# A change to a kernel

A Trainium2 kernel in raw Bass. Each change is traced through the code before it is run; then its result is given, and at the end why.

## The inputs

The reference program's inputs, by name, type and shape:

~~~text
L0_attn_x: float32 [1, 2048, 128]
L0_attn_Wq: float32 [128, 1024]
L0_attn_bq: float32 [1024]
L0_attn_Wk: float32 [128, 1024]
L0_attn_bk: float32 [1024]
L0_attn_Wv: float32 [128, 1024]
L0_attn_bv: float32 [1024]
L0_attn_Wo: float32 [1024, 128]
L0_attn_bo: float32 [128]
L0_ffn_gate_w: float32 [128, 8]
L0_ffn_w1: float32 [8, 128, 512]
L0_ffn_b1: float32 [8, 512]
L0_ffn_w2: float32 [8, 512, 128]
L0_ffn_b2: float32 [8, 128]
~~~

## The kernel

This version passes the check below. Parts that the changes do not touch are left out, as marked.

~~~python
import math
from contextlib import ExitStack
import numpy as np
import concourse.bass as bass
from concourse import mybir
ALU = mybir.AluOpType
ACT = mybir.ActivationFunctionType
F32 = mybir.dt.float32
F32R = mybir.dt.float32r
U32 = mybir.dt.uint32
P = 128
T, D = 2048, 128
H, DH = 16, 64
HD = H * DH
E, F = 8, 512
EPS = 1e-5
DEN_MIN = 1e-6
NC = T // P
SC = 4
NS = NC // SC
ST = SC * P
NP = H // 2
VW = DH + 1
CS = 2 * VW
GH = 4
NG = H // GH
FB = F // P
EJ = 2
QK_JOBS = 2 * NP
# ... lines 30 to 35 stand in the diff
STATS_AFTER, NORM_AFTER, NORMED_AFTER, YLOW_AFTER, BEST_AFTER = 1, 2, 3, 5, 6
STEPS = EJ * NS
AHEAD = 4
def step(n):
    return n % STEPS // NS, n % NS
def moe_block(nc, x, Wq, bq, Wk, bk, Wv, bv, Wo, bo, gate_w, w1, b1, w2, b2,
              c_rot, c_pair, c_ident, c_iota, out, rows):
    with ExitStack() as ctx:
        def sb(name, shape, dt=F32):
            return ctx.enter_context(nc.sbuf_tensor(name, shape, dt))
        def sem(name):
            return ctx.enter_context(nc.semaphore(name))
        ps = ctx.enter_context(nc.psum_tensor("ps", [P, 8, 512], F32))
        x_sb = sb("x_sb", [P, NC + SC, D])
        w_hi = [sb(f"w_hi{k}", [P, HD], F32R) for k in range(3)]
        w_lo = [sb(f"w_lo{k}", [P, HD], F32R) for k in range(3)]
        wo_sb = sb("wo_sb", [P, NP, D])
        gate_sb = sb("gate_sb", [P, E])
        gate_hi = sb("gate_hi", [P, E], F32R)
        gate_lo = sb("gate_lo", [P, E], F32R)
        brows = sb("brows", [2 * NP + E * FB, P])
        bcols = sb("bcols", [P, 2 * NP + E * FB])
# ... lines 58 to 64 stand in the diff
        neg_half = sb("neg_half", [P, NC])
        mv = sb("mv", [P, NC + SC, 2])
        st6 = sb("st6", [P, NC, 6])
        rstd = sb("rstd", [P, NC + SC])
        veps = sb("veps", [P, NC])
# ... lines 70 to 79 stand in the diff
        on = sb("on", [P, 2, H, DH])
        oT = sb("oT", [P, 2, NP, P])
        x2 = sb("x2", [P, SC, D])
# ... lines 83 to 100 left out
        comb = sb("comb", [P, SC, E])
        combT = sb("combT", [E, SC, P])
        w1_in = sb("w1_in", [P, EJ, F])
# ... lines 104 to 110 stand in the diff
            return attn.enter_context(nc.sbuf_tensor(name, shape, F32))
        qT = sb_attn("qT", [P, NP, ST])
# ... lines 113 to 119 stand in the diff
        hT_hi = sb("hT_hi", [P, 2, FB, ST], F32R)
        hT_lo = sb("hT_lo", [P, 2, FB, ST], F32R)
        w2_hi = sb("w2_hi", [P, EJ, FB, D], F32R)
        w2_lo = sb("w2_lo", [P, EJ, FB, D], F32R)
# ... lines 124 to 129 stand in the diff
        w1_load = [sem(f"w1_load{j}") for j in range(EJ)]
        w2_load = [sem(f"w2_load{j}") for j in range(EJ)]
        comb_load = [sem(f"comb_load{j}") for j in range(EJ)]
        brow_in = sem("brow_in")
        row_in = sem("row_in")
# ... lines 135 to 151 left out
        big_ps = sem("big_ps")
        big_ok = sem("big_ok")
        v_ps = sem("v_ps")
        v_add = sem("v_add")
        v_rot = sem("v_rot")
        kn_ps = sem("kn_ps")
        kn_ok = sem("kn_ok")
        cs_ok = sem("cs_ok")
        vone = sem("vone")
# ... lines 161 to 167 stand in the diff
        rden_ok = sem("rden_ok")
        on_ok = sem("on_ok")
        oT_ps = sem("oT_ps")
# ... lines 171 to 218 left out
        def _(sp):
            xv = x.rearrange("a (c p) d -> p (a c) d", p=P)
            sp.dma_start(x_sb[:, 0:SC, :], xv[:, 0:SC, :]).then_inc(x_in[0], 16)
# ... lines 222 to 228 stand in the diff
            for c in range(SC):
                sp.dma_start(pair[:, c, :], c_pair[:, c, :]).then_inc(pair_in[c], 16)
            sp.dma_start(bo_all[:], bo.rearrange("(a n) -> a n", a=1).broadcast_to([P, D])).then_inc(c_in, 16)
            for k in range(1, NS):
                sp.dma_start(x_sb[:, k * SC:(k + 1) * SC, :], xv[:, k * SC:(k + 1) * SC, :]).then_inc(x_in[k], 16)
            sp.dma_start(b2_sb[:], b2).then_inc(c_in, 16)
            sp.dma_start(iota[:], c_iota).then_inc(c_in, 16)
# ... lines 236 to 250 stand in the diff
            for j in range(EJ):
                sp.dma_start(comb_row[:, j, (NS - 1) * ST:], rows[j:j + 1, (NS - 1) * ST:].broadcast_to([P, ST])
                             ).then_inc(comb_load[j], 16)
            with sp.Fori(1, E // EJ) as i:
                for j in range(EJ):
                    sp.wait_ge(w1hi_ok, i * EJ + (j + 1 - EJ))
                    sp.wait_ge(w1lo_ok, i * EJ + (j + 1 - EJ))
                    sp.dma_start(w1_in[:, j, :], w1[bass.ds(i * EJ + j, 1), :, :].rearrange("e d f -> d (e f)")
                                 ).then_inc(w1_load[j], 16)
                    sp.wait_ge(w2hi_ok, i * EJ + (j + 1 - EJ))
                    sp.wait_ge(w2lo_ok, i * EJ + (j + 1 - EJ))
                    sp.dma_start(w2_in[:, j, :, :], w2[bass.ds(i * EJ + j, 1), :, :].rearrange("e (b p) d -> p (e b) d", p=P)
                                 ).then_inc(w2_load[j], 16)
                for j in range(EJ):
                    sp.wait_ge(part_ok, i * STEPS + (j + 1 - EJ) * NS)
                    sp.dma_start(comb_row[:, j, :], rows[bass.ds(i * EJ + j, 1), :].broadcast_to([P, T])
                                 ).then_inc(comb_load[j], 16)
            ov = out.rearrange("a (c p) d -> p (a c) d", p=P)
            for k in range(NS):
                sp.wait_ge(out_ok, k + 1)
                sp.dma_start(ov[:, k * SC:(k + 1) * SC, :], acc[:, k * SC:(k + 1) * SC, :]).then_inc(stored, 16)
            sp.wait_ge(stored, 16 * NS)
        @block.gpsimd
        def _(pool):
            pool.memset(neg_half[:], -0.5).then_inc(memsets, 1)
            pool.memset(state[:], 0.0).then_inc(memsets, 1)
            pool.memset(x_sb[:, NC:, :], 0.0).then_inc(memsets, 1)
            pool.memset(mv[:, NC:, :], 0.0).then_inc(memsets, 1)
            pool.memset(rstd[:, NC:], 0.0).then_inc(memsets, 1)
# ... lines 280 to 284 left out
            def normalise(i, c):
# ... lines 286 to 288 left out
                pool.tensor_tensor(on[:, c % 2, :, :], tcs[:, c % 2, :, 0:DH],
                                   rden[:, c % 2, :, None].broadcast_to([P, H, DH]), ALU.mult
                                   ).then_inc(on_ok, 1)
            def tail(i):
                pool.wait_ge(var2, i + 1)
                pool.tensor_tensor(rstd2[:], veps2[:], neg_half[:, 0:SC], ALU.pow).then_inc(rstd2_ok, 1)
                pool.wait_ge(yThi_ok, i + 1)
# ... lines 296 to 310 stand in the diff
            for j in range(EJ):
                pool.dma_start(comb_row[:, j, 0:(NS - 1) * ST], rows[j:j + 1, 0:(NS - 1) * ST]
                               .broadcast_to([P, (NS - 1) * ST])).then_inc(comb_early, 16)
            tail(NS - 1)
            def add(i, n):
                s = step(n)[1]
                pool.wait_ge(part_ok, i * STEPS + n + 1)
                pool.tensor_tensor(accT[:, s * ST:(s + 1) * ST], accT[:, s * ST:(s + 1) * ST],
                                   part[:, n % 2, :], ALU.add).then_inc(accT_ok, 1)
            pool.wait_ge(accT_zero, 1)
            for n in range(AHEAD - 1):
                add(0, n)
            with pool.Fori(0, E // EJ - 1) as i:
                for m in range(STEPS):
                    add(i, m + AHEAD - 1)
            for n in range(AHEAD - 1, NS):
                add(E // EJ - 1, n)
        @block.scalar
        def _(act):
# ... lines 330 to 334 left out
            for k in (1, 2, 0):
                act.wait_ge(wl_in[k], 16)
                act.activation(w_hi[k][:], w_in[k], ACT.Copy).then_inc(whi_ok, 1)
                if k == 1:
                    act.wait_ge(bT_ps, 1)
                    act.activation(bcols[:], ps[:, 7, 0:2 * NP + E * FB], ACT.Copy).then_inc(bT_ok, 1)
                    act.wait_ge(xT_ps, 1)
                    act.activation(xT_hi[:], ps[:, 6, :], ACT.Copy).then_inc(xThi_ok, 1)
            act.wait_ge(row_in, 16 * 3)
            act.activation(gate_hi[:], gate_sb[:], ACT.Copy).then_inc(whi_ok, 1)
            act.wait_ge(bT_ok, 1)
            def turn_out(i, c):
                for half in range(2):
                    act.wait_ge(oT_ps, i * 2 * SC + 2 * c + half + 1)
                    act.activation(oT[:, c % 2, half * 4:half * 4 + 4, :],
                                   ps[:, 6 + half, :].rearrange("p (a b) -> p a b", b=P), ACT.Copy
                                   ).then_inc(oT_ok, 1)
            def front(i, tail):
                def keys(m):
                    act.wait_ge(kn_ps, i * K_JOBS + m + 1)
                    act.activation(kn[:, m // 2, (m % 2) * 512:(m % 2) * 512 + 512], ps[:, 5, :], ACT.Copy
                                   ).then_inc(kn_ok, 1)
                for j in range(QK_JOBS):
                    if j in K_AT:
                        keys(K_AT[j])
                    dst = (kT if j < NP else qT)[:, j % NP, :]
                    col = (NP if j < NP else 0) + j % NP
                    act.wait_ge(big_ps, i * QK_JOBS + j + 1)
                    act.activation(dst, ps[:, j % 4, :], ACT.Relu, bias=bcols[:, col:col + 1]).then_inc(big_ok, 1)
                    if tail and j == OT_AT:
                        turn_out(i - 1, SC - 1)
                    if tail and j == YT_AT:
                        act.wait_ge(yT_ps, i)
                        act.activation(yT_hi[:], ps[:, 6, :], ACT.Copy).then_inc(yThi_ok, 1)
                keys(K_JOBS - 1)
            def x_turned(i):
                act.wait_ge(xT_ps, i + 1)
                act.activation(xT_hi[:], ps[:, 6, :], ACT.Copy).then_inc(xThi_ok, 1)
# ... lines 373 to 406 stand in the diff
                act.wait_ge(w1_load[j], i * 16 + 16)
                act.activation(b1_now[:, j * FB:(j + 1) * FB],
                               bcols[:, bass.ds((i * EJ + j) * FB + 2 * NP, FB)], ACT.Copy).then_inc(b1_ok, 1)
                act.activation(w1_hi[:, j, :], w1_in[:, j, :], ACT.Copy).then_inc(w1hi_ok, 1)
            def w2_high(i, j):
                act.wait_ge(w2_load[j], i * 16 + 16)
                act.activation(w2_hi[:, j, :, :], w2_in[:, j, :, :], ACT.Copy).then_inc(w2hi_ok, 1)
            def hidden(i, n, blocks=range(FB)):
# ... lines 415 to 417 left out
                for b in blocks:
                    act.wait_ge(h_ps, (i * STEPS + n) * FB + b + 1)
                    if n > 0:
                        act.wait_ge(hlo_ok, (i * STEPS + n - 1) * FB + b + 1)
                    act.activation(hT[:, b, :], ps[:, b, :], ACT.Gelu,
                                   bias=b1_now[:, j * FB + b:j * FB + b + 1]).then_inc(h_ok, 1)
                    if b >= 2:
                        odd = 1 if b == 2 else 3
                        if n >= 2 and b == 2:
                            act.wait_ge(y_ps, i * STEPS + n - 1)
# ... lines 428 to 434 stand in the diff
            turn_out(NS - 1, SC - 1)
            w1_high(0, 1)
# ... lines 437 to 439 left out
            act.activation(yT_hi[:], ps[:, 6, :], ACT.Copy).then_inc(yThi_ok, 1)
            w2_high(0, 1)
            act.wait_ge(gap_ok, NS)
            act.activation(th[:], gap[:], ACT.Tanh, scale=0.5).then_inc(th_ok, 1)
            hidden(0, 3, blocks=range(0, 2))
            comb_turned(NS - 1)
            hidden(0, 3, blocks=range(2, FB))
# ... lines 447 to 457 left out
        def _(dve):
            def norm1_stats(k):
# ... lines 460 to 468 left out
                dve.tensor_scalar(veps[:, k * SC:(k + 1) * SC], mv[:, k * SC:(k + 1) * SC, 1], EPS, None, ALU.add
                                  ).then_inc(var1, 1)
            def normed(i):
                for c in range(SC):
                    dve.tensor_scalar(xh[:, c, :], x_sb[:, bass.ds(i * SC + c, 1), :].rearrange("p a d -> p (a d)"),
                                      mv[:, bass.ds(i * SC + c, 1), 0], rstd[:, bass.ds(i * SC + c, 1)],
                                      ALU.subtract, ALU.mult).then_inc(xh_ok, 1)
# ... lines 476 to 478 left out
            def angles(i):
                dve.tensor_copy(cs4[:], rot[:, :, bass.ds(i * SC, SC)]).then_inc(cs_ok, 1)
            def x_low(i):
                dve.wait_ge(xThi_ok, i + 1)
                dve.tensor_tensor(xT_lo[:], ps[:, 6, :], f32(xT_hi[:]), ALU.subtract).then_inc(xTlo_ok, 1)
            def ones_columns(i):
                dve.wait_ge(cs_ok, i + 1)
                for c in range(SC):
# ... lines 487 to 494 stand in the diff
                                  ALU.add).then_inc(v_add, 1)
                dve.wait_ge(v_add, i * V_JOBS + m + 1)
                for s in range(2):
                    last = dve.tensor_scalar(vcs[:, m // 2, (m % 2) * 8:(m % 2) * 8 + 8, s, 0:DH],
                                             vb[:, m % 2, :].rearrange("p (h d) -> p h d", d=DH),
                                             cs4[:, s, m // 2:m // 2 + 1], None, ALU.mult)
                last.then_inc(v_rot, 1)
            def front(i, tail):
                angles(i)
                ones_columns(i)
                for m in range(V_JOBS):
                    if m == V_JOBS - 1:
                        if not tail:
                            dve.wait_ge(c_in, 16 * 4)
# ... lines 509 to 515 stand in the diff
                        dve.tensor_tensor(gate_lo[:], gate_sb[:], f32(gate_hi[:]), ALU.subtract).then_inc(wlo_ok, 1)
                    if tail and m == STATS_AFTER:
                        norm2_stats(i - 1)
                    if tail and m == NORM_AFTER:
                        norm2(i - 1)
                    if tail and m == NORMED_AFTER:
                        normed2(i - 1)
                    if tail and m == YLOW_AFTER:
# ... lines 524 to 560 stand in the diff
            def residual(i, c):
                dve.wait_ge(wo_ps, i * SC + c + 1)
                dve.tensor_tensor(x2[:, c, :], ps[:, 7, 0:D], x2[:, c, :], ALU.add).then_inc(x2_ok, 1)
            def norm2_stats(i):
                residual(i, SC - 1)
# ... lines 566 to 570 left out
            def norm2(i):
# ... lines 572 to 577 left out
                dve.tensor_scalar(veps2[:], mv2[:, :, 1], EPS, None, ALU.add).then_inc(var2, 1)
# ... lines 579 to 584 left out
            def y_low(i):
                dve.wait_ge(yThi_ok, i + 1)
                dve.tensor_tensor(yT_lo[:], ps[:, 6, :], f32(yT_hi[:]), ALU.subtract).then_inc(yTlo_ok, 1)
            def best_two(i):
                dve.wait_ge(lg_ps, i + 1)
                dve.tensor_copy(lg[:], ps[:, 7, 0:SC * E].rearrange("p (c e) -> p c e", e=E)).then_inc(lg_ok, 1)
# ... lines 591 to 602 left out
            def combine(i):
                dve.wait_ge(idxf_ok, i + 1)
                dve.wait_ge(th_ok, i + 1)
                dve.tensor_scalar(wts[:, 0, :], th[:], 0.5, 0.5, ALU.mult, ALU.add)
                dve.tensor_scalar(wts[:, 1, :], th[:], -0.5, 0.5, ALU.mult, ALU.add).then_inc(wts_ok, 1)
                each = [P, 2, SC, E]
                dve.tensor_tensor(hot[:], iota[:, None, None, :].broadcast_to(each),
                                  idxf[:].rearrange("p c k -> p k c")[:, :, :, None].broadcast_to(each),
# ... lines 611 to 613 left out
                dve.tensor_tensor(hot[:], hot[:], wts[:, :, :, None].broadcast_to(each), ALU.mult).then_inc(hotw_ok, 1)
                dve.wait_ge(hotw_ok, i + 1)
                dve.tensor_tensor(comb[:], hot[:, 0, :, :], hot[:, 1, :, :], ALU.add).then_inc(comb_ok, 1)
            def open_sum(i):
                dve.wait_ge(b2_ps, i + 1)
                dve.tensor_tensor(acc[:, bass.ds(i * SC, SC), :], ps[:, 6, :].rearrange("p (c d) -> p c d", d=D),
                                  x2[:], ALU.add).then_inc(acc0_ok, 1)
            def open_residual(i):
# ... lines 622 to 649 stand in the diff
            normed(0)
            low_half(1, 1)
            x_low(0)
            low_half(2, 2)
            dve.wait_ge(row_in, 16 * 3)
# ... lines 655 to 665 left out
            def w2_low(i, j):
                dve.wait_ge(w2hi_ok, i * EJ + j + 1)
                dve.tensor_tensor(w2_lo[:, j, :, :], w2_in[:, j, :, :], f32(w2_hi[:, j, :, :]), ALU.subtract
                                  ).then_inc(w2lo_ok, 1)
            def halves(i, n):
                if n >= 2:
                    dve.wait_ge(y_ps, i * STEPS + n - 1)
                def low(b):
                    dve.wait_ge(hodd_ok if b % 2 else heven_ok, (i * STEPS + n) * (FB // 2) + b // 2 + 1)
                    dve.tensor_tensor(hT_lo[:, n % 2, b, :], hT[:, b, :], f32(hT_hi[:, n % 2, b, :]), ALU.subtract
                                      ).then_inc(hlo_ok, 1)
                for b in range(0, FB, 2):
                    dve.wait_ge(h_ok, (i * STEPS + n) * FB + b + 1)
# ... lines 679 to 683 left out
            def weigh(i, n, early=False, last=False):
# ... lines 685 to 692 left out
                dve.tensor_tensor(part[:, n % 2, :], ps[:, 4 + n % 2, :], comb_row[:, j, s * ST:(s + 1) * ST],
                                  ALU.mult).then_inc(part_ok, 1)
            def add_last(k):
                dve.wait_ge(accT_ok, E * NS - NS)
                dve.wait_ge(part_ok, E * NS - NS + k + 1)
                dve.tensor_tensor(accT[:, k * ST:(k + 1) * ST], accT[:, k * ST:(k + 1) * ST],
                                  part[:, k % 2, :], ALU.add).then_inc(accT_end, 1)
            def store(k):
                dve.wait_ge(back_ps, k + 1)
                dve.tensor_tensor(acc[:, k * SC:(k + 1) * SC, :], ps[:, 6 + k % 2, :].rearrange("p (c d) -> p c d", d=D),
                                  acc[:, k * SC:(k + 1) * SC, :], ALU.add).then_inc(out_ok, 1)
            w1_low(0, 0)
            finish(NS - 1)
            dve.wait_ge(o_ps, NS * GROUPS)
# ... lines 707 to 744 left out
        def _(pe):
            mm = pe.matmul
# ... lines 747 to 755 left out
            def front(i, tail):
                pe.wait_ge(xThi_ok, i + 1)
                pe.wait_ge(xTlo_ok, i + 1)
                def block(j):
                    if j >= 4:
                        pe.wait_ge(big_ok, i * QK_JOBS + j - 3)
# ... lines 762 to 765 left out
                    split3(ps[:, j % 4, :], (w_hi[w], w_lo[w]), (xT_hi, xT_lo),
                           lambda t: t[:, b * P:(b + 1) * P], lambda t: t[:]).then_inc(big_ps, 1)
                def values(m):
                    if m >= 1:
                        pe.wait_ge(v_add, i * V_JOBS + m)
                    if not tail and m == 0:
                        pe.wait_ge(whi_ok, 2)
                        pe.wait_ge(wlo_ok, 2)
                    c, half = m // 2, m % 2
                    split3(ps[:, 4, :], (xT_hi, xT_lo), (w_hi[2], w_lo[2]),
                           lambda t: t[:, c * P:(c + 1) * P], lambda t: t[:, half * 512:half * 512 + 512]
                           ).then_inc(v_ps, 1)
                def keys(m):
                    if m == 0:
                        pe.wait_ge(big_ok, i * QK_JOBS + NP)
                    else:
                        pe.wait_ge(kn_ok, i * K_JOBS + m)
                    for q in range(4):
                        last = pe.transpose(ps[:, 5, q * P:(q + 1) * P],
                                            kT[:, (m % 2) * 4 + q, m // 2 * P:(m // 2 + 1) * P], ident[:])
# ... lines 786 to 792 stand in the diff
                    if j in V_AT:
                        values(V_AT[j])
                    if tail and j == OT_AT:
                        turn_out(i - 1, SC - 1)
                    if tail and j == WO_AT:
                        project(i - 1, SC - 1)
                    if tail and j == YT_AT:
                        turn_y(i - 1)
                    if tail and j == GATE_AT:
                        gate(i - 1)
# ... lines 803 to 855 stand in the diff
                    if half == 1 and c >= 1:
                        pe.wait_ge(x2_ok, i * SC + c)
                    for q in range(4):
                        pr = half * 4 + q
                        last = pe.transpose(ps[:, 6 + half, q * P:(q + 1) * P],
                                            on[:, c % 2, 2 * pr:2 * pr + 2, :].rearrange("p h d -> p (h d)"),
                                            ident[:])
                    last.then_inc(oT_ps, 1)
            def project(i, c):
                pe.wait_ge(oT_ok, i * 2 * SC + 2 * c + 2)
                for pr in range(NP):
                    last = mm(ps[:, 7, 0:D], oT[:, c % 2, pr, :], wo_sb[:, pr, :], start=(pr == 0), stop=(pr == NP - 1))
                last.then_inc(wo_ps, 1)
            def turn_y(i):
                pe.wait_ge(yh_ok, i + 1)
                for c in range(SC):
                    last = pe.transpose(ps[:, 6, c * P:(c + 1) * P], yh[:, c, :], ident[:])
                last.then_inc(yT_ps, 1)
            def gate(i):
                pe.wait_ge(yThi_ok, i + 1)
                pe.wait_ge(yTlo_ok, i + 1)
                for c in range(SC):
                    last = split3(ps[:, 7, c * E:(c + 1) * E], (yT_hi, yT_lo), (gate_hi, gate_lo),
                                  lambda t: t[:, c * P:(c + 1) * P], lambda t: t[:])
                last.then_inc(lg_ps, 1)
            def turn_comb(i):
                pe.wait_ge(comb_ok, i + 1)
                for c in range(SC):
                    last = pe.transpose(ps[0:E, 7, c * P:(c + 1) * P], comb[:, c, :], ident[:])
                last.then_inc(cT_ps, 1)
            def biases(i):
                pe.wait_ge(cT_ok, i + 1)
                for c in range(SC):
# ... lines 889 to 910 stand in the diff
            pe.transpose(ps[:, 7, 0:2 * NP + E * FB], brows[:], ident[0:2 * NP + E * FB, 0:2 * NP + E * FB]
                         ).then_inc(bT_ps, 1)
# ... lines 913 to 921 left out
            def hidden(i, n, first=False, blocks=range(FB)):
                j, s = step(n)
                if s == 0:
                    pe.wait_ge(w1hi_ok, i * EJ + n // NS + 1)
# ... lines 926 to 933 stand in the diff
                           lambda t: t[:, j, b * P:(b + 1) * P], lambda t: yTall[:, t, s * ST:(s + 1) * ST]
                           ).then_inc(h_ps, 1)
            def down(i, n, blocks=range(FB)):
# ... lines 937 to 942 left out
                o = ps[:, 4 + n % 2, :]
                for b in blocks:
                    pe.wait_ge(hlo_ok, (i * STEPS + n) * FB + b + 1)
                    mm(o, w2_hi[:, j, b, :], hT_hi[:, n % 2, b, :], start=(b == 0), stop=False)
                    mm(o, w2_hi[:, j, b, :], hT_lo[:, n % 2, b, :], start=False, stop=False)
                    last = mm(o, w2_lo[:, j, b, :], hT_hi[:, n % 2, b, :], start=False, stop=(b == FB - 1))
                if blocks[-1] == FB - 1:
                    last.then_inc(y_ps, 1)
            def turn_back(k):
                if k >= 2:
                    pe.wait_ge(out_ok, k - 1)
                pe.wait_ge(accT_end, k + 1)
                for c in range(SC):
# ... lines 956 to 962 stand in the diff
            pe.wait_ge(xTlo_ok, NS + 1)
            turn_out(NS - 1, SC - 1)
            hidden(0, 1)
            project(NS - 1, SC - 1)
# ... lines 967 to 972 left out
            down(0, 2, blocks=range(3, FB))
# ... lines 974 to 976 left out
            hidden(0, 3, blocks=range(2, FB))
            biases(NS - 1)
# ... lines 979 to 990 left out
            turn_back(NS - 1)
_INS = ["L0_attn_x", "L0_attn_Wq", "L0_attn_bq", "L0_attn_Wk", "L0_attn_bk", "L0_attn_Wv", "L0_attn_bv",
# ... lines 993 to 1011 stand in the diff
    out = nc.dram_tensor("out", (1, T, D), F32, kind="ExternalOutput").ap()
    rows = nc.dram_tensor("rows", (E, T), F32).ap()
    moe_block(nc, *args, out, rows)
    r = run_bass_kernel_spmd(nc, [arrays], core_ids=[0])
    return r.results[0]["out"]
~~~

## The check

Each version is built for the chip and then run in the instruction-level simulator with its race detector on. The run must end, and the outputs must be finite and agree with the reference within bounds. A version can fail by a data race, a semaphore race, a deadlock, NaN or inf, wrong values, a read of memory that it has not written, or a refusal by the build. The simulator fills memory that was never written with NaN and refuses most reads of bytes that still belong to an earlier tile.

## Change 1, to the kernel above

~~~diff
--- before.py
+++ after.py
@@ -30,6 +30,8 @@
 V_JOBS = 2 * SC
 K_JOBS = 2 * SC
 GROUPS = SC * NG
+PH = 2 * GH
+PAIRS = GROUPS // 2
 V_AT = {2 * _m + 2: _m for _m in range(V_JOBS - 1)}
 K_AT = {NP + 1 + _m: _m for _m in range(K_JOBS - 1)}
 OT_AT, WO_AT, YT_AT, GATE_AT = 3, 5, 11, 14
@@ -58,7 +60,7 @@
         bv_all = sb("bv_all", [P, HD])
         bo_all = sb("bo_all", [P, D])
         b2_sb = sb("b2_sb", [E, D])
-        rot = sb("rot", [P, 2, NC])
+        rot = sb("rot", [P, 4, NC])
         pair = sb("pair", [P, SC, P])
         ident = sb("ident", [P, P])
         iota = sb("iota", [P, E])
@@ -70,10 +72,9 @@
         xh = sb("xh", [P, SC, D])
         xT_hi = sb("xT_hi", [P, ST], F32R)
         xT_lo = sb("xT_lo", [P, ST], F32R)
-        cs4 = sb("cs4", [P, 2, SC])
-        am = sb("am", [P, 2, 2, 2 * P])
+        cs4 = sb("cs4", [P, 4, SC])
+        am = sb("am", [P, 2, 2, PH // 2, P])
         state = sb("state", [P, NP, CS])
-        tc = sb("tc", [P, 2, 2, GH // 2, VW])
         tcs = sb("tcs", [P, 2, H, VW])
         rden = sb("rden", [P, 2, H])
         dmax = sb("dmax", [P, 2, H])
@@ -104,7 +105,6 @@
         w1_hi = w_hi[0][:].rearrange("p (j f) -> p j f", j=EJ)
         w1_lo = w_lo[0][:].rearrange("p (j f) -> p j f", j=EJ)
         b1_now = sb("b1_now", [P, EJ * FB])
-        w2_in = sb("w2_in", [P, EJ, FB, D])
         acc = x_sb
         attn = ExitStack()
         def sb_attn(name, shape):
@@ -113,7 +113,8 @@
         kT = sb_attn("kT", [P, NP, ST])
         kn = sb_attn("kn", [P, SC, HD])
         w_in = [kn[:, k, :] for k in (3, 1, 2)]
-        vb = sb_attn("vb", [P, 2, HD // 2])
+        os = sb_attn("os", [P, 2, 2, 3 * CS])
+        vb = os[:].rearrange("p a r n -> p (a r n)")[:, 0:HD].rearrange("p (a n) -> p a n", a=2)
         vcs = sb_attn("vcs", [P, SC, H, 2, VW])
         attn.close()
         hT = sb("hT", [P, FB, ST])
@@ -124,6 +125,7 @@
         comb_row = sb("comb_row", [P, EJ, T])
         part = sb("part", [P, 2, ST])
         accT = sb("accT", [P, T])
+        w2_in = sb("w2_in", [P, EJ, FB, D])
         x_in = [sem(f"x_in{k}") for k in range(NS)]
         pair_in = [sem(f"pair_in{c}") for c in range(SC)]
         wl_in = [sem(f"wl_in{k}") for k in range(3)]
@@ -161,7 +163,7 @@
         sc_ps = sem("sc_ps")
         am_ok = sem("am_ok")
         o_ps = sem("o_ps")
-        tc_ok = sem("tc_ok")
+        os_ok = sem("os_ok")
         tcs_ok = sem("tcs_ok")
         st_ok = sem("st_ok")
         dmax_ok = sem("dmax_ok")
@@ -222,7 +224,7 @@
             sp.dma_start(w_in[1], Wk).then_inc(wl_in[1], 16)
             sp.dma_start(ident[:], c_ident).then_inc(brow_in, 16)
             sp.dma_start(w_in[2], Wv).then_inc(wl_in[2], 16)
-            sp.dma_start(rot[:], c_rot.rearrange("p (a c) -> p a c", a=2)).then_inc(row_in, 16)
+            sp.dma_start(rot[:], c_rot.rearrange("p (a c) -> p a c", a=4)).then_inc(row_in, 16)
             sp.dma_start(bv_all[:], bv.rearrange("(a n) -> a n", a=1).broadcast_to([P, HD])).then_inc(row_in, 16)
             sp.dma_start(gate_sb[:], gate_w).then_inc(row_in, 16)
             sp.dma_start(w_in[0], Wq).then_inc(wl_in[0], 16)
@@ -236,15 +238,20 @@
             sp.dma_start(wo_sb[:], Wo.rearrange("(b p) n -> p b n", p=P)).then_inc(c_in, 16)
             for j in range(EJ):
                 sp.dma_start(w1_in[:, j, :], w1[j]).then_inc(w1_load[j], 16)
-                sp.dma_start(w2_in[:, j, :, :], w2[j].rearrange("(b p) d -> p b d", p=P)).then_inc(w2_load[j], 16)
+            def first_w2():
+                sp.wait_ge(o_ps, NS * GROUPS)
+                sp.wait_ge(st_ok, NS * GROUPS)
+                for j in range(EJ):
+                    sp.dma_start(w2_in[:, j, :, :], w2[j].rearrange("(b p) d -> p b d", p=P)).then_inc(w2_load[j], 16)
             with sp.Fori(1, NS) as i:
                 for c in range(SC):
-                    sp.wait_ge(am_ok, i * GROUPS - GROUPS + (c + 1) * NG)
+                    sp.wait_ge(am_ok, i * PAIRS - PAIRS + (c + 1) * 2)
                     sp.dma_start(pair[:, c, :], c_pair[:, bass.ds(i * SC + c, 1), :].rearrange("p a t -> p (a t)")
                                  ).then_inc(pair_in[c], 16)
                 sp.wait_ge(cT_ok, i)
                 sp.dma_start(rows[:, bass.ds(i * ST - ST, ST)], combT[:].rearrange("e c p -> e (c p)")
                              ).then_inc(comb_out, 16)
+            first_w2()
             sp.wait_ge(cT_ok, NS)
             sp.dma_start(rows[:, (NS - 1) * ST:], combT[:].rearrange("e c p -> e (c p)")).then_inc(comb_out, 16)
             sp.wait_ge(comb_out, 16 * NS)
@@ -296,15 +303,24 @@
                 pool.tensor_copy(yTall[:, 0, bass.ds(i * ST, ST)], f32(yT_hi[:])).then_inc(yT_all, 1)
                 pool.wait_ge(yTlo_ok, i + 1)
                 pool.tensor_copy(yTall[:, 1, bass.ds(i * ST, ST)], f32(yT_lo[:])).then_inc(yT_all, 1)
+            def carry(i, n):
+                g = n % NG
+                pool.wait_ge(os_ok, i * GROUPS + n + 1)
+                pool.tensor_tensor(state[:, 2 * g:2 * g + 2, :], state[:, 2 * g:2 * g + 2, :],
+                                   os[:, n % 2, :, 2 * CS:], ALU.add).then_inc(st_ok, 1)
             for c in range(SC):
+                for n in range(c * NG, (c + 1) * NG):
+                    carry(0, n)
                 normalise(0, c)
             with pool.Fori(1, NS) as i:
                 tail(i - 1)
                 for c in range(SC):
+                    for n in range(c * NG, (c + 1) * NG):
+                        carry(i, n)
                     if c < 2:
                         pool.wait_ge(oT_ps, (i - 1) * 2 * SC + 2 * (c + SC - 1))
                     normalise(i, c)
-            pool.wait_ge(o_ps, NS * GROUPS)
+            pool.wait_ge(st_ok, NS * GROUPS)
             pool.memset(accT[:], 0.0).then_inc(accT_zero, 1)
             pool.wait_ge(comb_out, 16 * (NS - 1))
             pool.wait_ge(v_rot, NS * V_JOBS)
@@ -373,34 +389,37 @@
             def comb_turned(i):
                 act.wait_ge(cT_ps, i + 1)
                 act.activation(combT[:], ps[0:E, 7, :].rearrange("p (a b) -> p a b", b=P), ACT.Copy).then_inc(cT_ok, 1)
-            def cos_part(i, n):
-                c = n // NG
+            def out_sums(i, n):
                 act.wait_ge(o_ps, i * GROUPS + n + 1)
+                if n == 0:
+                    act.wait_ge(v_rot, i * V_JOBS + V_JOBS)
                 if n >= 2:
+                    act.wait_ge(st_ok, i * GROUPS + n - 1)
                     act.wait_ge(tcs_ok, i * GROUPS + n - 1)
-                act.activation(tc[:, n % 2, :, :, :],
-                               ps[:, 2 + 2 * (n % 2):4 + 2 * (n % 2), 0:2 * CS]
-                               .rearrange("p a (b s v) -> p a b s v", b=2, s=2)[:, :, :, 0, :],
-                               ACT.Copy, scale=cs4[:, 0, c:c + 1]).then_inc(tc_ok, 1)
+                act.activation(os[:, n % 2, :, :], ps[:, 2 + 2 * (n % 2):4 + 2 * (n % 2), 0:3 * CS],
+                               ACT.Copy).then_inc(os_ok, 1)
             def attention(i, tail):
-                for n in range(GROUPS - 1):
+                for n in range(GROUPS - 2):
                     c, g = n // NG, n % NG
                     if g == 2 and c >= 1:
                         turn_out(i, c - 1)
-                    cos_part(i, n)
+                    out_sums(i, n)
                     if tail and n == 1:
                         act.wait_ge(gap_ok, i)
                         act.activation(th[:], gap[:], ACT.Tanh, scale=0.5).then_inc(th_ok, 1)
                     if tail and n == 3:
                         comb_turned(i - 1)
-                    if n == GROUPS - 2:
-                        x_turned(i + 1)
+                turn_out(i, SC - 2)
+                x_turned(i + 1)
                 if tail:
                     act.wait_ge(comb_out, i * 16)
+            def last_pair(i):
+                out_sums(i, GROUPS - 2)
+                out_sums(i, GROUPS - 1)
             front(0, False)
             attention(0, False)
             with act.Fori(1, NS) as i:
-                cos_part(i - 1, GROUPS - 1)
+                last_pair(i - 1)
                 front(i, True)
                 attention(i, True)
             def w1_high(i, j):
@@ -428,7 +447,7 @@
                         act.wait_ge(h_ok, (i * STEPS + n) * FB + odd + 1)
                         act.activation(hT_hi[:, n % 2, odd, :], hT[:, odd, :], ACT.Copy).then_inc(hodd_ok, 1)
             w1_high(0, 0)
-            cos_part(NS - 1, GROUPS - 1)
+            last_pair(NS - 1)
             act.wait_ge(o_ps, NS * GROUPS)
             w2_high(0, 0)
             hidden(0, 0)
@@ -487,8 +506,11 @@
                     for s in range(2):
                         last = dve.tensor_copy(vcs[:, c, :, s, DH], cs4[:, s, c:c + 1].broadcast_to([P, H]))
                 last.then_inc(vone, 1)
-            def values(i, m):
+            def values(i, m, tail):
                 dve.wait_ge(v_ps, i * V_JOBS + m + 1)
+                if tail and m == 0:
+                    dve.wait_ge(st_ok, i * GROUPS)
+                    dve.wait_ge(tcs_ok, i * GROUPS)
                 if m >= 2:
                     dve.wait_ge(v_rot, i * V_JOBS + m - 1)
                 dve.tensor_tensor(vb[:, m % 2, :], ps[:, 4, :], bv_all[:, (m % 2) * 512:(m % 2) * 512 + 512],
@@ -509,7 +531,7 @@
                         masked(i, 0)
                     if not tail and 4 <= m < NS + 3:
                         norm1_stats(m - 3)
-                    values(i, m)
+                    values(i, m, tail)
                     if not tail and m == 0:
                         low_half(0, 3)
                         dve.wait_ge(whi_ok, 4)
@@ -524,37 +546,30 @@
                         y_low(i - 1)
                     if tail and m == BEST_AFTER:
                         best_two(i - 1)
-            def masked(i, n):
-                c = n // NG
-                if n % NG == 0:
+            def masked(i, p):
+                c = p // 2
+                if p % 2 == 0:
                     dve.wait_ge(pair_in[c], i * 16 + 16)
-                dve.wait_ge(sc_ps, i * GROUPS + n + 1)
-                if n >= 2:
-                    dve.wait_ge(o_ps, i * GROUPS + n - 1)
-                dve.tensor_tensor(am[:, n % 2, :, :].rearrange("p r (q t) -> p r q t", t=P),
-                                  ps[:, 0:2, 0:2 * P].rearrange("p r (q t) -> p r q t", t=P),
-                                  pair[:, c, None, None, :].broadcast_to([P, 2, 2, P]), ALU.mult).then_inc(am_ok, 1)
+                dve.wait_ge(sc_ps, i * PAIRS + p + 1)
+                if p >= 2:
+                    dve.wait_ge(o_ps, i * GROUPS + 2 * p - 2)
+                dve.tensor_tensor(am[:, p % 2, :, :, :],
+                                  ps[:, 0:2, :].rearrange("p r (q t) -> p r q t", t=P),
+                                  pair[:, c, None, None, :].broadcast_to([P, 2, PH // 2, P]), ALU.mult).then_inc(am_ok, 1)
             def taken(i, n, opening=False):
                 c, g = n // NG, n % NG
-                ob = ps[:, 2 + 2 * (n % 2):4 + 2 * (n % 2), :]
                 if g == 0 and c >= 2:
                     dve.wait_ge(on_ok, i * SC + c - 1)
-                dve.wait_ge(tc_ok, i * GROUPS + n + 1)
-                dve.tensor_tensor(state[:, 2 * g:2 * g + 2, :], ob[:, :, 2 * CS:3 * CS],
-                                  state[:, 2 * g:2 * g + 2, :], ALU.add).then_inc(st_ok, 1)
-                for r in range(2):
-                    if opening:
-                        last = dve.tensor_copy(tcs[:, c % 2, g * GH + r:(g + 1) * GH:2, :], tc[:, n % 2, r, :, :])
-                        continue
-                    last = dve.scalar_tensor_tensor(
-                        out=tcs[:, c % 2, g * GH + r:(g + 1) * GH:2, :],
-                        in0=ob[:, r, 0:2 * CS].rearrange("p (b s v) -> p b s v", b=2, s=2)[:, :, 1, :],
-                        scalar=cs4[:, 1, c:c + 1], in1=tc[:, n % 2, r, :, :],
-                        op0=ALU.mult, op1=ALU.add)
-                last.then_inc(tcs_ok, 1)
+                dve.wait_ge(os_ok, i * GROUPS + n + 1)
+                taker = tcs[:, c % 2, g * GH:(g + 1) * GH, :].rearrange("p (r b) v -> p r (b v)", r=2)
+                if opening:
+                    dve.tensor_copy(taker, os[:, n % 2, :, 0:CS]).then_inc(tcs_ok, 1)
+                else:
+                    dve.scalar_tensor_tensor(out=taker, in0=os[:, n % 2, :, CS:2 * CS], scalar=cs4[:, 2, c:c + 1],
+                                             in1=os[:, n % 2, :, 0:CS], op0=ALU.mult, op1=ALU.add).then_inc(tcs_ok, 1)
                 if g == NG - 1:
                     dve.wait_ge(tcs_ok, i * GROUPS + n + 1)
-                    dve.tensor_scalar(dmax[:, c % 2, :], tcs[:, c % 2, :, DH], DEN_MIN, None, ALU.max
+                    dve.tensor_scalar(dmax[:, c % 2, :], tcs[:, c % 2, :, DH], cs4[:, 3, c:c + 1], None, ALU.max
                                       ).then_inc(dmax_ok, 1)
                     dve.wait_ge(dmax_ok, i * SC + c + 1)
                     dve.reciprocal(rden[:, c % 2, :], dmax[:, c % 2, :]).then_inc(rden_ok, 1)
@@ -622,28 +637,29 @@
                 dve.tensor_tensor(x2[:], x_sb[:, bass.ds(i * SC, SC), :],
                                   bo_all[:, None, :].broadcast_to([P, SC, D]), ALU.add).then_inc(x2_open, 1)
             def finish(i):
+                taken(i, GROUPS - 2)
                 taken(i, GROUPS - 1)
                 residual(i, SC - 2)
             def attention(i, tail):
-                for n in range(GROUPS):
-                    if tail and n == 6:
+                for p in range(1, PAIRS):
+                    masked(i, p)
+                    if tail and p == 3:
                         open_sum(i - 1)
                         dve.wait_ge(acc0_ok, i)
-                    if n >= 1:
-                        masked(i, n)
-                        taken(i, n - 1, opening=not tail and n <= NG)
-                    if tail and n == 3:
+                    for n in (2 * p - 2, 2 * p - 1):
+                        taken(i, n, opening=not tail and n < NG)
+                    if tail and p == 1:
                         combine(i - 1)
-                    if n == 7:
+                    if p == 3:
                         open_residual(i)
-                    if n == 2 * NG:
+                    if p == 4:
                         if not tail:
                             dve.wait_ge(rstd1_ok, NS)
                         normed(i + 1)
-                    if n % NG == 1 and n > 2 * NG:
-                        if n // NG == 2:
+                    if p % 2 == 1 and p > 4:
+                        if p == 5:
                             dve.wait_ge(x2_open, i + 1)
-                        residual(i, n // NG - 2)
+                        residual(i, p // 2 - 2)
                 x_low(i + 1)
             norm1_stats(0)
             dve.wait_ge(rstd1_ok, 1)
@@ -786,7 +802,7 @@
                     last.then_inc(kn_ps, 1)
                 for j in range(QK_JOBS):
                     if tail and j == 2:
-                        pe.wait_ge(tcs_ok, i * GROUPS)
+                        pe.wait_ge(os_ok, i * GROUPS)
                     if j in K_AT:
                         keys(K_AT[j])
                     block(j)
@@ -803,53 +819,70 @@
                 scores(i, 0)
                 values(V_JOBS - 1)
                 keys(K_JOBS - 1)
-            def scores(i, n):
-                if n == 0:
+            def scores(i, p):
+                if p == 0:
                     pe.wait_ge(big_ok, i * QK_JOBS + QK_JOBS - 2)
+                c = p // 2
+                if p >= 1:
+                    pe.wait_ge(am_ok, i * PAIRS + p)
+                for b in range(PH // 2):
+                    for r in range(2):
+                        rows, of = slice(64 * r, 64 * r + 64), p % 2 * (PH // 2) + b
+                        last = mm(ps[:, r, b * P:(b + 1) * P], kT[rows, of, c * P:(c + 1) * P],
+                                  qT[rows, of, c * P:(c + 1) * P], start=True, stop=True)
+                last.then_inc(sc_ps, 1)
+            def before(i, n):
                 c, g = n // NG, n % NG
-                if n >= 1:
-                    pe.wait_ge(am_ok, i * GROUPS + n)
-                for h in range(g * GH, (g + 1) * GH):
-                    r = slice(64 * (h % 2), 64 * (h % 2) + 64)
-                    col = (h % GH) // 2 * P
-                    last = mm(ps[:, h % 2, col:col + P], kT[r, h // 2, c * P:(c + 1) * P],
-                              qT[r, h // 2, c * P:(c + 1) * P], start=True, stop=True)
-                last.then_inc(sc_ps, 1)
-            def outputs(i, n, opening=False):
-                c, g = n // NG, n % NG
-                pe.wait_ge(am_ok, i * GROUPS + n + 1)
                 if n == 0:
                     pe.wait_ge(big_ok, i * QK_JOBS + QK_JOBS)
                 if n == 1:
                     pe.wait_ge(v_add, i * V_JOBS + V_JOBS)
                     pe.wait_ge(kn_ok, i * K_JOBS + K_JOBS)
                 if n >= 2:
-                    pe.wait_ge(tcs_ok, i * GROUPS + n - 1)
-                    pe.wait_ge(st_ok, i * GROUPS + n - 1)
+                    pe.wait_ge(os_ok, i * GROUPS + n - 1)
                 if c >= 1:
                     pe.wait_ge(st_ok, i * GROUPS + n - NG + 1)
+                for q in range(2):
+                    for r in range(2):
+                        rows = slice(64 * r, 64 * r + 64)
+                        mm(ps[:, 2 + 2 * (n % 2) + r, 0:2 * CS].rearrange("p (s b v) -> p b s v", s=2, b=2)[:, q, :, :],
+                           qT[rows, 2 * g + q, c * P:(c + 1) * P],
+                           state[rows, 2 * g + q, :].rearrange("p (s v) -> p s v", s=2),
+                           start=(q == 0), stop=False, skip_group_check=True)
+            def within(i, n, opening):
+                c, g = n // NG, n % NG
+                pe.wait_ge(am_ok, i * PAIRS + n // 2 + 1)
+                if opening and n == 0:
+                    pe.wait_ge(big_ok, i * QK_JOBS + QK_JOBS)
+                if opening and n == 1:
+                    pe.wait_ge(v_add, i * V_JOBS + V_JOBS)
+                    pe.wait_ge(kn_ok, i * K_JOBS + K_JOBS)
+                if opening and n >= 2:
+                    pe.wait_ge(os_ok, i * GROUPS + n - 1)
                 if g == 0:
                     pe.wait_ge(v_rot, i * V_JOBS + 2 * c + 2)
                     pe.wait_ge(kn_ok, i * K_JOBS + 2 * c + 2)
                     pe.wait_ge(vone, i + 1)
-                vh = lambda h: vcs[:, c, h, :, :].rearrange("p s v -> p (s v)")
-                for h in range(g * GH, (g + 1) * GH):
-                    q, r = h % GH // 2, h % 2
-                    for t in (64, 0):
-                        mm(ps[t:t + 64, 2 + 2 * (n % 2) + r, q * CS:q * CS + VW],
-                           am[:, n % 2, r, q * P + t:q * P + t + 64], vcs[:, c, h, 0, :],
-                           start=(q == 0), stop=opening, skip_group_check=True)
-                for h in range(g * GH, g * GH if opening else (g + 1) * GH):
-                    q, r = h % GH // 2, h % 2
-                    rows = slice(64 * r, 64 * r + 64)
-                    mm(ps[:, 2 + 2 * (n % 2) + r, q * CS:(q + 1) * CS], qT[rows, h // 2, c * P:(c + 1) * P],
-                       state[rows, h // 2, :], start=False, stop=True, skip_group_check=True)
-                for h in (1, 0, 3, 2):
-                    h += g * GH
-                    q, r = h % GH // 2, h % 2
-                    last = mm(ps[64 * r:64 * r + 64, 2 + 2 * (n % 2) + q, 2 * CS:3 * CS],
-                              kn[:, c, h * DH:(h + 1) * DH], vh(h), start=True, stop=True, skip_group_check=True)
+                for q in range(2):
+                    for r in range(2):
+                        for t in (64, 0):
+                            mm(ps[t:t + 64, 2 + 2 * (n % 2) + r, q * VW:q * VW + VW],
+                               am[:, n // 2 % 2, r, (2 * g + q) % (PH // 2), t:t + 64],
+                               vcs[:, c, g * GH + 2 * r + q, 0, :],
+                               start=(opening and q == 0), stop=True, skip_group_check=True)
+                for q in range(2):
+                    for r in (1, 0):
+                        last = mm(ps[64 * r:64 * r + 64, 2 + 2 * (n % 2) + q, 2 * CS:3 * CS],
+                                  kn[:, c, (2 * g + q) * P + r * DH:(2 * g + q) * P + (r + 1) * DH],
+                                  vcs[:, c, g * GH + 2 * r + q, :, :].rearrange("p s v -> p (s v)"),
+                                  start=True, stop=True, skip_group_check=True)
                 last.then_inc(o_ps, 1)
+            def outputs(i, p, opening=False):
+                for n in (2 * p, 2 * p + 1):
+                    if not opening:
+                        before(i, n)
+                for n in (2 * p, 2 * p + 1):
+                    within(i, n, opening)
             def turn_out(i, c):
                 pe.wait_ge(on_ok, i * SC + c + 1)
                 for half in range(2):
@@ -889,22 +922,21 @@
                     last = mm(ps[:, 6, c * D:(c + 1) * D], combT[:, c, :], b2_sb[:], start=True, stop=True)
                 last.then_inc(b2_ps, 1)
             def attention(i, tail):
-                for n in range(GROUPS + 1):
-                    if 1 <= n < GROUPS:
-                        scores(i, n)
-                    if n >= 1:
-                        outputs(i, n - 1, opening=not tail and n <= NG)
-                    if tail and n == 4:
+                for p in range(1, PAIRS + 1):
+                    if p < PAIRS:
+                        scores(i, p)
+                    if tail and p == 3:
+                        biases(i - 1)
+                    outputs(i, p - 1, opening=not tail and p <= 2)
+                    if tail and p == 2:
                         turn_comb(i - 1)
-                    if tail and n == 5:
-                        biases(i - 1)
-                    if n % NG == 2 and n >= NG:
-                        if n // NG == 1 and tail:
+                    if p % 2 == 1 and p >= 3:
+                        if p == 3 and tail:
                             pe.wait_ge(acc0_ok, i)
-                        turn_out(i, n // NG - 1)
-                    if n % NG == 0 and n >= 2 * NG:
-                        project(i, n // NG - 2)
-                    if n == GROUPS - 1:
+                        turn_out(i, p // 2 - 1)
+                    if p % 2 == 0 and p >= 4:
+                        project(i, p // 2 - 2)
+                    if p == PAIRS - 1:
                         pe.wait_ge(oT_ok, i * 2 * SC + 2 * (SC - 1))
                         turn_x(i + 1)
             pe.wait_ge(brow_in, 16 * 4)
@@ -926,8 +958,7 @@
                     pe.wait_ge(w1lo_ok, i * EJ + n // NS + 1)
                 for b in blocks:
                     if first and b == 2:
-                        pe.wait_ge(tcs_ok, NS * GROUPS)
-                        pe.wait_ge(st_ok, NS * GROUPS)
+                        pe.wait_ge(os_ok, NS * GROUPS)
                     if n > 0:
                         pe.wait_ge(h_ok, (i * STEPS + n - 1) * FB + b + 1)
                     split3(ps[:, b, :], (w1_hi, w1_lo), (0, 1),
@@ -956,7 +987,7 @@
                     last = pe.transpose(ps[:, 6 + k % 2, c * D:(c + 1) * D],
                                         accT[:, k * ST + c * P:k * ST + (c + 1) * P], ident[:])
                 last.then_inc(back_ps, 1)
-            pe.wait_ge(am_ok, NS * GROUPS)
+            pe.wait_ge(am_ok, NS * PAIRS)
             pe.wait_ge(yT_all, 2 * (NS - 1))
             hidden(0, 0, first=True)
             pe.wait_ge(xThi_ok, NS + 1)
@@ -993,19 +1024,25 @@
         "L0_attn_Wo", "L0_attn_bo", "L0_ffn_gate_w", "L0_ffn_w1", "L0_ffn_b1", "L0_ffn_w2", "L0_ffn_b2"]
 def shape_constants():
     angles = np.float32(math.pi / (2.0 * T)) * np.arange(T, dtype=np.float32)
-    rot = np.stack([np.cos(angles), np.sin(angles)]).astype(np.float32)
-    rot = np.ascontiguousarray(rot.reshape(2, NC, P).transpose(2, 0, 1).reshape(P, 2 * NC))
+    cosw, sinw = np.cos(angles).astype(np.float64), np.sin(angles).astype(np.float64)
+    rot = np.stack([cosw, sinw, sinw / cosw, DEN_MIN / cosw]).astype(np.float32)
+    rot = np.ascontiguousarray(rot.reshape(4, NC, P).transpose(2, 0, 1).reshape(P, 4 * NC))
     cos, sin = np.cos(angles).reshape(NC, P), np.sin(angles).reshape(NC, P)
     tan = (sin.astype(np.float64) / cos.astype(np.float64))
     pair = (1.0 + tan[:, :, None] * tan[:, None, :]) * np.triu(np.ones((P, P)))
     pair = np.ascontiguousarray(pair.transpose(1, 0, 2).astype(np.float32))
     iota = np.tile(np.arange(E, dtype=np.float32), (P, 1))
     return {"c_rot": rot, "c_pair": pair, "c_ident": np.eye(P, dtype=np.float32), "c_iota": iota}
+def heads_in_blocks(a):
+    parts = a.reshape(-1, NG, 2, 2, DH).transpose(0, 1, 3, 2, 4)
+    return np.ascontiguousarray(parts).reshape(a.shape)
 def kernel(**inputs):
     import concourse.bacc as bacc
     from concourse.bass_utils import run_bass_kernel_spmd
     nc = bacc.Bacc("TRN2", target_bir_lowering=False, num_devices=1)
     arrays = {f"in_{name}": np.ascontiguousarray(inputs[name]) for name in _INS}
+    for name in ("L0_attn_Wq", "L0_attn_Wk", "L0_attn_bq", "L0_attn_bk"):
+        arrays[f"in_{name}"] = heads_in_blocks(arrays[f"in_{name}"])
     arrays.update(shape_constants())
     args = [nc.dram_tensor(n, a.shape, mybir.dt.from_np(a.dtype), kind="ExternalInput").ap()
             for n, a in arrays.items()]
~~~

### Trace

1. Hunks, in the diff's order.
 - Constants: `PH` = 8, `PAIRS` = 8.
 - `rot` and `cs4` grow to 4 rows. `am` becomes [P,2,2,4,128] and `tc` goes.
 - `w2_in` moves after `accT`, into the reused attention region. `vb` becomes a view of the new `os` [P,2,2,390].
 - `tc_ok` becomes `os_ok`.
 - SP: pair reload counts change, and `first_w2` waits `o_ps` and `st_ok`.
 - Pool: `carry` adds `os` to `state`. The `accT` memset waits `st_ok`.
 - ACT: `out_sums` copies 390 columns of two banks. The last two groups go to `last_pair`.
 - DVE: `values` gets waits; `masked` works per pair; `taken` reads `os`; the schedule is rebuilt.
 - PE: `scores` per pair, `before`/`within`, a new schedule, tail waits.
 - Host: four rows in `rot`, and permuted Wq, Wk, bq, bk.

2. Head order. `heads_in_blocks` moves original head 4g+2a+b to position (g, b, a), so pair 2g+q, half r holds head 4g+2r+q. `within` uses `vcs[:, c, g * GH + 2 * r + q, ...]` and `kn` columns `(2 * g + q) * P + r * DH`, which agree. `taker` splits four heads as `(r b)`, so it lands at 4g+2r+b, natural order for `on` and `wo_sb`.

3. PSUM columns. `within` adds at `q * VW`, which is s=0, b=q. The new state sum sits at 260:390; 390 is below 512. Are written bits right? `before` starts at q=0, clearing the bank on four quadrants; q=1 overwrites clear columns; `within` has no start and adds. The `kn` matmuls clear bits again, but they follow every sum of that bank pair, and the Trainium skill's PSUM page says clearing removes bits, not data. Opening: q=0 starts on partitions 64-127 and then 0-63, and q=1 finds clear bits. The numbers hold.

4. In opening, columns 130:260 get no product, yet `out_sums` copies 0:390. Never written? Banks 2 and 3 took whole-width blocks `ps[:, j % 4, :]`, bank 4 `values`, bank 5 the `keys` transposes. The copy is finite, and the opening `taken` reads only `os[:, n % 2, :, 0:CS]`.

5. Scores fill banks 0 and 1 with 4x128 columns; row halves use different banks. `am` index `(2*g+q) % 4` at pair n//2: n=2 has g=2, pairs 4 and 5, indices 0 and 1, and p=1 gives `of` = 4, 5. Slot reuse: `masked` p=2 waits `o_ps` 2, so n=0,1 are done; p=7 waits 12, so n=11 is done. `scores` p waits `am_ok` p. At p=0, `big_ok` 14 covers j=12 and 13, the last in banks 0 and 1. The pair reload for c=3 waits 8 `am_ok` in its iteration, which matches.

6. Values. Dividing by cos leaves s0 + tan·s1, and the floor becomes `DEN_MIN / cosw`; the quotient is unchanged. The last angle keeps a positive cosine. `normalise` divides by the scaled denominator.

7. `os` against `vb`. Does ACT write `os` over a live `vb`? At n=0 it waits all eight `v_rot`. Does `values(i, 0)` overwrite a live `os`? It waits `st_ok` and `tcs_ok` at i*16, all readers. Slots: n=2 waits `st_ok` 1 and `tcs_ok` 1, the two readers of n=0. For n=0,1 of a later i, the `v_rot` wait lies behind those DVE waits.

8. `before(i, n)` for c=0 has no `st_ok` wait, and the front wait became `os_ok`. Could PE read `state` before Pool's last carry? `values(1)` on PE waits `v_add` i*8+1, which DVE increments only after `dve.wait_ge(st_ok, i * GROUPS)`. That precedes `before(i, 0)`. For c≥1, n=4 waits `st_ok` 1, n=15 waits 12. Pool's own read of `state` after its previous write follows the same chain through `os_ok`. The first carry follows the Pool memset of the same partitions. Whether lines 280-284 or the omitted DVE lines wait `memsets` is not shown.

9. Other PSUM reuse. The DVE no longer reads banks 2-5 for outputs, so `os_ok` i*16 at j==2 covers `block(2)`, `block(3)`, `values(0)` and `keys`. `before` n=0 waits `big_ok` 16; n=1 waits `v_add` and `kn_ok`; n=2 waits `os_ok` 1.

10. Deadlock, middle trip. PE p=2 ends at `turn_comb`, needing `combine`, which DVE runs at p=1 after `taken` 0,1; `th_ok` comes after `out_sums(1)`. PE p=3 issues `scores(3)`, then `biases` waits `cT_ok`, given after `out_sums(3)`, whose matmuls were p=2. DVE p=3 masks, then `open_sum`; PE `turn_out(0)` waits `acc0_ok`. All move.

11. Last trips. PE p=7: `turn_out(2)` waits `on_ok` 3 (`taken(11)`, DVE p=6) and `x2_ok` 2. That residual follows `taken` 12,13, fed by `outputs(6)`, already issued. ACT copies 12,13 before its explicit `turn_out(i, SC - 2)`, so no circle. PE p=8 needs `os_ok` 13 and 14, both given. `last_pair` needs `tcs_ok` 14 and `st_ok` 14, from `taken(13)` and `carry(13)`. ACT runs it before `front`, so PE at j==2 is released.

12. Reused region in bytes from `qT`: `os` 49152-55392, `vcs` 55392-88672; afterwards `comb_row` 49152-65536, `part` to 69632, `accT` to 77824, `w2_in` 77824-81920. So `w2_in` lies on `vcs`, whose last reader is counted by `o_ps`; `first_w2` waits 64. The Pool's early `comb_row` DMA covers `os`: is `taken` 15 finished? Pool passed `normalise(NS-1, 3)`, which consumes `rden`, incremented after `dve.wait_ge(tcs_ok, ...)`; its own wait is in lines 286-288, left out. SP's part for j=0 covers `os` words 1536-1559, only the carry's columns, behind `st_ok`. ACT's `w2_high(0, 0)` stands after `last_pair`, so `first_w2` can be met.

13. Space: `rot` +128, `cs4` +32, `am` +4096, `tc` -2080, `w2_in` -4096, `os` over `vb` +2144, net +224 bytes; the later block (81920) is below the attention block (88672). A printed-line estimate stands near 185 KiB, but lines 83-100 are left out, so the total cannot be formed.

14. Operands. `carry` on Pool is SBUF only, as GpSimd needs. `masked` has one PSUM input. `out_sums` reads PSUM and writes fp32 SBUF. All legal.

15. Weighing: no fault appeared. The riskiest new access is `before` reading `state` that Pool now writes, closed by `dve.wait_ge(st_ok, i * GROUPS)` ahead of `v_add`. The remaining doubts are the space and the left-out waits. A pass is forecast.

Verdict before the run: it passes the check (chance of passing: 84 in 100).

### Result

The version failed with a data race.

~~~text
RaceCondition: Single-core race (core 0)
READ(qT) without proper synchronization with prior op WRITE(qT) which is Activation instruction #33, but this READ is only synchronized with Activation instructions through #32.
Prior Instruction I-511 : ACT Activation wait:S[big_ps]>=16 out=[dt.float32@qT_set+3584:[[4096, 128], [1, 512]]] in=[dt.float32@ps_set+1536:[[4096, 128], [1, 512]], dt.float32@bcols_set+7:[[48, 128], [1, 1]], 1, 0] func=ActivationFunctionType.Relu  update:S[big_ok]++1
Current Instruction I-2515 :  PE Matmult out=[dt.float32@ps_set+384:[[4096, 128], [1, 128]]] in=[dt.float32@qT_set+3584:[[4096, 64], [1, 128]], dt.float32@kT_set+3584:[[4096, 64], [1, 128]]] start_tensor_calc=True stop_tensor_calc=True tile_size=(64, 128) tile_position=(0, 0) 
~~~

## Trying a fix

PE reads `qT` block 7 (offset 3584 = 7 * 512) before it is ordered behind the ACT Relu that writes it, job j=15, which waits `big_ps` 16. The matmul writes `ps` at 384, bank 0, b=3, so it is `scores(0, 1)`: `of` = 1 * 4 + 3 = 7. Its only printed wait is `am_ok` 1. `scores(i, 0)` waited `big_ok` 14, through j=13; `keys(7)` waits `kn_ok` 7, whose copy follows the Relu of j=14 but precedes that of j=15. The change made the second `scores` call read blocks 4 to 7, ahead of `outputs(i, 0)` with its `big_ok` 16. A repair needs `big_ok` at i * 16 + 16 before that call's matmuls. Placed at p == 1 it leaves p=0, which reads blocks 0 to 3, its own sufficient wait.

~~~diff
--- before.py
+++ after.py
@@ -824,4 +824,6 @@
                     pe.wait_ge(big_ok, i * QK_JOBS + QK_JOBS - 2)
                 c = p // 2
+                if p == 1:
+                    pe.wait_ge(big_ok, i * QK_JOBS + QK_JOBS)
                 if p >= 1:
                     pe.wait_ge(am_ok, i * PAIRS + p)
~~~

The count i * 16 + 16 includes the Relu of j=15 in each trip, and later `scores` calls follow on PE. No circle arises: `block(15)` is issued in `front`, and that Relu needs nothing from `scores(i, 1)`. No memory is added, and the later waits on the same count stay harmless. The remaining risk is a second fault hidden by this early stop, in the `os` and `vb` reuse, the carried `state` or the moved `w2_in`; their printed waits hold on recount. Chance of passing: 85 in 100.

The patched version passed the check.

The run confirms that one `big_ok` wait at p == 1 removes the reported race and that no second fault showed behind it; the patched version was not run on a chip. The patch cures the fault. It gives up only the unsound start of `scores(i, 1)` before the last Relu; `scores(i, 0)` keeps its earlier wait. The shape of the change stays, and no other printed place needs mending.

## Why change 1 failed

The deciding rule is on the Trainium skill's architecture page: engines run in parallel and synchronize only through semaphores. So a chip could read block 7 of `qT` before the last Relu has written it; how often it would was not measured.

In the passing kernel `scores(i, 1)` reached only blocks 2 and 3. `outputs(i, 0)`, with its `big_ok` 16 wait, was issued on PE before `scores(i, 2)` and `scores(i, 3)`, the first calls to read blocks 4 to 7.

The trace in hindsight. Step 5 went wrong. It wrote "At p=0, `big_ok` 14 covers j=12 and 13, the last in banks 0 and 1", which answers only whether the PSUM banks are free. The same wait also has to cover the `qT` blocks read. The step ran p = 1 only to `of` = 4 and 5 for n = 2, leaving out b = 2 and 3, hence blocks 6 and 7.

Step 9 then noted that "`before` n=0 waits `big_ok` 16" without placing it in PE order. The printed loop shows `scores(i, p)` with p = 1 before `outputs(i, p - 1, ...)`, so that wait comes after the read. In the failing trip, i = 0, `opening` skips `before`, and the same wait in `within` (`if opening and n == 0`) also comes after the read.

Step 15 consequently named the `state` read as the riskiest access, although the `qT` read was the one left open.

To carry over. When a change makes one call read more data, or moves it ahead of another call, list every operand block it reads against the waits already passed at that point in the queue and the writes that they order before it. A wait that frees its PSUM banks does not by itself cover its SBUF inputs.
